# A change to a kernel

A Trainium2 kernel in raw Bass. Each change is traced through the code before it is run; then its result is given, and at the end why.

## The inputs

The reference program's inputs, by name, type and shape:

~~~text
x: float32 [10000, 512]
src: int32 [2500]
dst: int32 [2500]
edge_attr_8: float32 [2500, 8]
edge_weight: float32 [2500]
node_vec: float32 [10000]
L0_gnn_ln_g: float32 [512]
L0_gnn_ln_b: float32 [512]
L0_gnn_Wq: float32 [512, 512]
L0_gnn_bq: float32 [512]
L0_gnn_Wk: float32 [512, 512]
L0_gnn_bk: float32 [512]
L0_gnn_Wv: float32 [512, 512]
L0_gnn_bv: float32 [512]
L0_gnn_W1: float32 [512, 512]
L0_gnn_b1: float32 [512]
L0_gnn_W2: float32 [512, 512]
L0_gnn_b2: float32 [512]
L0_ffn_Wr: float32 [512, 4]
L0_ffn_br: float32 [4]
L0_ffn_Wgate: float32 [4, 512, 4]
L0_ffn_bgate: float32 [4, 4]
L0_ffn_W1: float32 [16, 512, 32]
L0_ffn_W3: float32 [16, 512, 32]
L0_ffn_W2: float32 [16, 32, 512]
L1_gnn_W0_1: float32 [512, 512]
L1_gnn_W1_1: float32 [512, 512]
L1_gnn_b1: float32 [512]
L1_gnn_W0_2: float32 [512, 512]
L1_gnn_W1_2: float32 [512, 512]
L1_gnn_b2: float32 [512]
L1_ffn_router_w: float32 [512, 8]
L1_ffn_w1: float32 [8, 512, 32]
L1_ffn_b1: float32 [8, 32]
L1_ffn_w2: float32 [8, 32, 512]
L1_ffn_b2: float32 [8, 512]
L1_ffn_gamma: float32 [8, 512]
L1_ffn_beta: float32 [8, 512]
~~~

## The kernel

This version passes the check below. Parts that the changes do not touch are left out, as marked.

~~~python
from contextlib import ExitStack
import concourse.bass as bass
from concourse import mybir
F32 = mybir.dt.float32
F32R = mybir.dt.float32r
BF16 = mybir.dt.bfloat16
I32 = mybir.dt.int32
ALU = mybir.AluOpType
ACT = mybir.ActivationFunctionType
X_AXIS = mybir.AxisListType.X
P = 128
D = 512
KC = D // P
N = 10000
NG = 20
T = 4
GR = T * P
NT = NG * T
NPAD = NG * GR
E = 2500
ET = 20
EG = ET // T
EP = ET * P
HEADS = 8
HD = D // HEADS
NO_SLOT = 1 << 20
REC_S = 12
REC_D = 4
EXPERTS0 = 16
XS = 4
# ... lines 31 to 36 left out
def ds(a, n):
    return bass.ds(a, n)
# ... lines 39 to 42 left out
def hold(eng):
    eng.nop(nofuse=True)
class Steps:
    def __init__(self, eng, sem, base=0):
        self.eng, self.sem, self.base, self.n = eng, sem, base, 0
# ... lines 48 to 51 left out
    def settle(self):
        self.eng.wait_ge(self.sem, self.base + self.n)
# ... lines 54 to 61 left out
    def sb(self, name, shape, dt=F32):
        return self.stack.enter_context(self.nc.sbuf_tensor(f"{self.tag}_{name}", shape, dt, side=self.side))
    def ps(self, name):
        return self.stack.enter_context(self.nc.psum_tensor(f"{self.tag}_{name}", [P, D], F32))
    def sem(self, name):
        self.sems.append(self.nc.alloc_semaphore(name=f"{self.tag}_{name}"))
        return self.sems[-1]
# ... lines 69 to 72 left out
def sort_phase(nc, a, k):
    with ExitStack() as stack:
        c = Core(nc, stack, "sort")
        raw = {x: c.sb(f"raw_{x}", [P, EP], I32) for x in "sd"}
        row = {x: c.sb(f"row_{x}", [P, EP]) for x in "sd"}
        col_i = {x: c.sb(f"col_i_{x}", [P, ET], I32) for x in "sd"}
# ... lines 79 to 81 left out
        middle = {x: c.sb(f"middle_{x}", [P, ET]) for x in "sd"}
        tri = c.sb("tri", [P, P])
        diag = {x: c.sb(f"diag_{x}", [P, ET, P]) for x in "sd"}
        mask = {e: c.sb(f"mask_{e}", [P, 4, EP], BF16) for e in ("dve", "act")}
        ones = c.sb("ones", [P, 1], BF16)
        one = c.sb("one", [1, 1])
        rank_row = {x: c.sb(f"rank_row_{x}", [1, EP]) for x in "sd"}
        rank = {x: c.sb(f"rank_{x}", [P, ET], I32) for x in "sd"}
# ... lines 90 to 96 stand in the diff
        rec_in, rec_made = c.sem("rec_in"), c.sem("rec_made")
        dve, act = c.sem("dve"), c.sem("act")
        mask_made = {e: c.sem(f"mask_made_{e}") for e in ("dve", "act")}
# ... lines 100 to 107 left out
        tails_made, stored, scattered = c.sem("tails_made"), c.sem("stored"), c.sem("scattered")
        block = stack.enter_context(nc.Block())
        @block.sync
        def _(sp):
            for x in "sd":
                sp.dma_start(raw[x][:], a[f"key_{x}"].broadcast_to([P, EP])).then_inc(keys_in, 16)
# ... lines 114 to 124 stand in the diff
            pool.memset(tri[:], 0.5).then_inc(tri_made, 1)
            pool.wait_ge(tri_made, 1)
# ... lines 127 to 132 stand in the diff
                               base=0, pattern=[[-1, P]], channel_multiplier=1).then_inc(tri_made, 1)
            r = Steps(pool, rec_made)
            r(pool.memset(rec["s"][:, :, 2 + HEADS:REC_S], 0))
# ... lines 136 to 144 left out
            for n, (x, out) in enumerate((("s", k.rec_s), ("d", k.rec_d))):
                pool.wait_ge(rank_made, n + 1)
                for t in range(ET):
                    pool.indirect_dma_start(out[:, :], bass.IndirectOffsetOnAxis(ap=rank[x][:, t:t + 1], axis=0),
                                            rec[x][:, t, :], None, bounds_check=EP - 1,
                                            oob_is_err=False).then_inc(scattered, 16)
            pool.wait_ge(scattered, 2 * ET * 16)
        def mask_pieces(j):
            return (0, j * P), (j * P + P, EP), (j * P, j * P + P)
        @block.vector
        def _(v):
# ... lines 156 to 163 left out
            for x in "sd":
                s(v.tensor_scalar(lower[x][:], col[x][:], -1.0, -0.5, ALU.mult, ALU.add))
                s(v.tensor_scalar(upper[x][:], col[x][:], -1.0, 0.5, ALU.mult, ALU.add))
                s(v.tensor_scalar(middle[x][:], col[x][:], -1.0, -0.25, ALU.mult, ALU.add))
# ... lines 168 to 173 left out
            def masks(x):
                for j in range(ET):
# ... lines 176 to 180 left out
                    before, after, own = mask_pieces(j)
# ... lines 182 to 206 left out
        def _(act_):
            act_.wait_ge(dve, 14)
            for x in "sd":
                for j in range(ET):
# ... lines 211 to 214 left out
                    before, after, own = mask_pieces(j)
# ... lines 216 to 223 left out
                    act_.activation(m[:, own[0]:own[1]], diag[x][:, j, :], ACT.Sign,
                                    bias=middle[x][:, j:j + 1]).then_inc(mask_made["act"], 1)
# ... lines 226 to 255 left out
def attention_phase(nc, a, k):
    with ExitStack() as stack:
# ... lines 258 to 263 left out
        bias = c.sb("bias", [P, 3, KC])
# ... lines 265 to 276 left out
        with ExitStack() as inner:
# ... lines 278 to 292 left out
            w12 = ci.sb("w12", [P, KC, D])
# ... lines 294 to 301 left out
            def _(sp):
                for x, t, w in (("s", k.rec_s, REC_S), ("d", k.rec_d, REC_D)):
                    sp.dma_start(rec[x][:], t[0:EP, :].rearrange("(t p) w -> p t w", p=P)).then_inc(recs_in, 16)
# ... lines 305 to 319 left out
                for x in "sd":
                    sp.dma_start(k.slot[x][:], k.slots[x].rearrange("(p n) o -> p (n o)", p=P)).then_inc(slots_in, 16)
                sp.wait_ge(slots_in, 32)
            @block.gpsimd
            def _(pool):
# ... lines 325 to 334 left out
                s.link(pool.affine_select(out=headsel[:], in_=headsel[:], compare_op=ALU.is_ge, fill=0.0, base=0,
                                          pattern=[[P, KC], [-HD, HEADS]], channel_multiplier=1))
                s.link(pool.affine_select(out=headsel[:], in_=headsel[:], compare_op=ALU.is_ge, fill=0.0, base=HD - 1,
                                          pattern=[[-P, KC], [HD, HEADS]], channel_multiplier=-1))
# ... lines 339 to 342 left out
                for n, x in enumerate("sd"):
                    pool.wait_ge(chain, 8 * (n + 1))
                    for t in range(ET):
                        pool.indirect_dma_start(k.slots[x][:, :],
                                                bass.IndirectOffsetOnAxis(ap=slot_at[x][:, t:t + 1], axis=0),
                                                own_place[:, t:t + 1], None, bounds_check=NPAD - 1,
                                                oob_is_err=False).then_inc(slots_out, 16)
            @block.vector
            def _(v):
# ... lines 352 to 381 left out
                for c4 in range(KC):
                    v.wait_ge(w12_done, c4 + 1)
                    v.tensor_copy(w12[:, c4, :], pw[c4 % 2][:]).then_inc(w_scaled, 1)
                v.wait_ge(hi_made, 4)
                v.tensor_tensor(lo["w12"][:], w12[:], hi["w12"][:].bitcast(F32), ALU.subtract).then_inc(split_done, 1)
# ... lines 387 to 390 left out
            def _(act_):
# ... lines 392 to 400 left out
                act_.activation(hi["w12"][:], w12[:], ACT.Copy).then_inc(hi_made, 1)
# ... lines 402 to 439 left out
def project_edges(nc, a, k, stack, hi, lo, bias, headsel, scores, value):
# ... lines 441 to 458 left out
    at_made = c.sem("at_made")
# ... lines 460 to 471 left out
    def gather(pool, g, x):
        n = "sd".index(x)
        pool.wait_ge(turned[x], 4 * g + 4)
        hold(pool)
        pool.tensor_copy(at[x][:], k.rec["s"][:, ds(4 * g, T), n]).then_inc(at_made, 1)
        pool.wait_ge(at_made, 3 * g + n + 1)
        hold(pool)
        for t in range(T):
            pool.indirect_dma_start(rows[x][:, t, :], None, a["x"][:, :],
                                    bass.IndirectOffsetOnAxis(ap=at[x][:, t:t + 1], axis=0),
                                    bounds_check=NPAD - 1, oob_is_err=False).then_inc(rows_in[x][t], 16)
# ... lines 483 to 513 left out
        var, mean = mv[x][:, :, 1], mv[x][:, :, 0]
# ... lines 515 to 693 left out
    stored = [c.sem(f"stored{n}") for n in range(2)]
# ... lines 695 to 784 left out
def chunks(source):
    return source.rearrange("(c p) n -> p c n", p=P)
def dense0_phase(nc, a, k):
    with ExitStack() as stack:
# ... lines 789 to 806 left out
        gain = c.sb("gain", [P, T])
        rbias = c.sb("rbias", [P, SETS * 4])
        before = c.sb("before", [P, 4, 4])
# ... lines 810 to 812 left out
        NS = T * SETS
# ... lines 814 to 832 left out
        at_made, val_made = c.sem("at_made"), c.sem("val_made")
# ... lines 834 to 853 left out
        def in_range(i, c_, ahead):
            return not isinstance(i, int) or 0 <= c_ + ahead < NG
# ... lines 856 to 905 left out
            def gather(g, t):
                if t == 0:
                    pool.wait_ge(x1_made, 4 * g + 4)
                    hold(pool)
                    pool.tensor_copy(at[:], k.slot["s"][:, ds(T * g, T)]).then_inc(at_made, 1)
                pool.tensor_tensor(val[:, t, :], k.b12[:], k.zeros[:], ALU.add).then_inc(val_made, 1)
                pool.wait_ge(val_made, 4 * g + t + 1)
                pool.wait_ge(at_made, g + 1)
                hold(pool)
                pool.indirect_dma_start(val[:, t, :], None, k.values[:, :],
                                        bass.IndirectOffsetOnAxis(ap=at[:, t:t + 1], axis=0),
                                        bounds_check=EP - 1, oob_is_err=False).then_inc(val_in[t], 16)
            def add(g, u, t):
                pool.wait_ge(x0_normed, 4 * g + t + 1)
                pool.wait_ge(val_in[t], 16 * g + 16)
                pool.tensor_tensor(x[u][:, t, :], x[u][:, t, :], val[:, t, :], ALU.add).then_inc(x1_made, 1)
# ... lines 922 to 984 left out
        def _(v):
# ... lines 986 to 1043 left out
            def back_end(g):
                v.wait_ge(pow_done[2], g + 1)
                v.tensor_tensor(shift[2][:], shift[2][:], rs[2][:], ALU.mult).then_inc(stats[2], 1)
                v.tensor_tensor(k.dev[:, ds(T * g, T)], ve[2][:], rs[2][:], ALU.mult).then_inc(dev_made, 1)
# ... lines 1048 to 1145 left out
        def _(act_):
# ... lines 1147 to 1149 left out
            def norm0(g, u, t):
                if t == 0:
                    act_.wait_ge(shift_made[0], 2 * g + 2)
                act_.activation(x[u][:, t, :], x[u][:, t, :], ACT.Identity, bias=shift[0][:, t:t + 1],
                                scale=gain[:, t:t + 1]).then_inc(x0_normed, 1)
            def norm1(g, u):
                act_.wait_ge(shift_made[1], g + 1)
                for t in range(T):
                    act_.wait_ge(turned, 4 * g + t + 1)
                    act_.activation(xf[:, t, :], x[u][:, t, :], ACT.Identity, bias=shift[1][:, t:t + 1],
                                    scale=rs[1][:, t:t + 1]).then_inc(x1_normed, 1)
# ... lines 1161 to 1164 left out
            def tanh(g, cc):
                act_.wait_ge(up_done, 4 * g + cc + 1)
                act_.wait_ge(hl_made, 4 * g + cc + 1)
                act_.activation(act_out[:, cc % 2, :], pa[cc % 2][:], ACT.Tanh, scale=0.5).then_inc(tanh_done, 1)
# ... lines 1169 to 1182 left out
            def finish(g, u, t):
                if t == 0:
                    act_.wait_ge(stats[2], 5 * g + 5)
                act_.wait_ge(y_out[t % 2], 32 * g + 16 * (t // 2) + 16)
                act_.activation(y[:, t % 2, :], x[u][:, t, :], ACT.Identity, bias=shift[2][:, t:t + 1],
                                scale=rs[2][:, t:t + 1]).then_inc(y_made, 1)
            def body(i, c_):
                g, n1 = i * XS + c_, (c_ + 1) % 2
                u, u1, u2 = (c_ - 1) % XS, (c_ + 1) % XS, (c_ + 2) % XS
                front, mid, behind = in_range(i, c_, 2), in_range(i, c_, 1), in_range(i, c_, -1)
# ... lines 1193 to 1245 left out
        def _(pe):
            pe.sem_inc(turned, 4)
            pe.sem_inc(down_done, 4)
            pe.sem_inc(mix_turned, 1)
# ... lines 1250 to 1297 left out
            def body(i, c_):
                g, n, n1 = i * XS + c_, c_ % 2, (c_ + 1) % 2
                mid = in_range(i, c_, 1)
# ... lines 1301 to 1335 left out
            logits(0, 0)
            turn_logits(0)
# ... lines 1338 to 1344 stand in the diff
        stage = [c.sb(f"stage{n}", [P, KC, D]) for n in range(len(jobs))]
        loaded = [c.sem(f"loaded{n}") for n in range(len(jobs))]
        weight_high, weight_low = c.sem("weight_high"), c.sem("weight_low")
        at = c.sb("at", [P, T], I32)
# ... lines 1349 to 1355 left out
        at_made = c.sem("at_made")
        rows_in = [c.sem(f"rows_in{t}") for t in range(T)]
# ... lines 1358 to 1363 stand in the diff
        def _(pool):
            with pool.Fori(0, EG) as g:
                pool.wait_ge(scaled, 4 * g + 4)
                hold(pool)
                pool.tensor_copy(at[:], k.rec["d"][:, ds(T * g, T), 0]).then_inc(at_made, 1)
                pool.tensor_copy(weights[:], k.rec["d"][:, ds(T * g, T), 2].bitcast(F32)).then_inc(at_made, 1)
                pool.wait_ge(at_made, 2 * g + 2)
                for t in range(T):
                    pool.wait_ge(turned, 4 * g + t + 1)
                    hold(pool)
                    pool.indirect_dma_start(rows[:, t, :], None, source[:, :],
                                            bass.IndirectOffsetOnAxis(ap=at[:, t:t + 1], axis=0),
                                            bounds_check=NPAD - 1, oob_is_err=False).then_inc(rows_in[t], 16)
            if beside:
                beside.constants(pool)
        def copy_row(act_, g, t):
            act_.wait_ge(done, 4 * g + t + 1 + 2)
            act_.wait_ge(stored[t % 2], 32 * g + 16 * (t // 2) + 16)
            act_.activation(out[:, t % 2, :], po[t % 2][:], ACT.Copy).then_inc(row_out, 1)
        @block.scalar
        def _(act_):
            act_.sem_inc(row_out, 2)
            act_.sem_inc(scaled, 4)
            def scale(g, t):
                act_.wait_ge(rows_in[t], 16 * g + 16)
                act_.wait_ge(at_made, 2 * g + 2)
                act_.activation(rows[:, t, :], rows[:, t, :], ACT.Copy, scale=weights[:, t:t + 1]).then_inc(scaled, 1)
# ... lines 1391 to 1406 left out
            def split_high(n):
                act_.wait_ge(loaded[n], 16)
                act_.activation(jobs[n][1][:], stage[n][:], ACT.Copy).then_inc(weight_high, 1)
# ... lines 1410 to 1421 left out
        def _(v):
            v.sem_inc(lo_made, 4)
# ... lines 1424 to 1431 left out
            with v.Fori(0, EG) as g:
                for t in range(T):
# ... lines 1434 to 1437 left out
                    for kc in range(KC):
                        own = slice(kc * P, kc * P + P)
# ... lines 1440 to 1447 left out
            v.wait_ge(weight_low, len(jobs))
            if beside:
                beside.arithmetic(v)
        @block.tensor
        def _(pe):
            pe.sem_inc(turned, 4)
            pe.sem_inc(done, 2)
            def turn(g, t):
                pe.wait_ge(scaled, 4 * g + t + 1 + 4)
                pe.wait_ge(summed, 4 * g + t - 1 + 4)
                for kc in range(KC):
                    own = slice(kc * P, kc * P + P)
                    last = pe.transpose(ptr[t % 2][:, own], rows[:, t, own], k.ident[:])
                last.then_inc(turned, 1)
            def product(g, t):
                pe.wait_ge(lo_made, 4 * g + t + 1 + 4)
                pe.wait_ge(row_out, 4 * g + t + 1)
                for kc in range(KC):
                    own = slice(kc * P, kc * P + P)
                    last = split3(pe, po[t % 2][:], (sh[:, t % 2, own], sl[:, t % 2, own]),
# ... lines 1468 to 1482 left out
            if beside:
                beside.products(pe)
        @block.sync
# ... lines 1486 to 1491 stand in the diff
                beside.loads(sp)
            with sp.Fori(0, EG) as g:
                for t in range(T):
                    sp.wait_ge(row_out, 4 * g + t + 3)
# ... lines 1496 to 1501 stand in the diff
        w = {n: [c.sb(f"{n}_{h}", [P, KC, D], F32R) for h in ("hi", "lo")] for n in ("w11", "w01", "w02")}
        messages(nc, k, "msg1", k.y, [(chunks(a[f"g_{n}"]), *w[n]) for n in ("w11", "w01", "w02")], k.message1)
        yin = c.sb("yin", [P, T, D])
        msg = c.sb("msg", [P, T, D])
        at = c.sb("at", [P, T], I32)
        diag = c.sb("diag", [P, NT])
        dg, dg2 = c.sb("dg", [P, T]), c.sb("dg2", [P, T])
        bias = [c.sb(f"bias{n}", [P, D]) for n in range(2)]
        yh, yl, hh, hl = (c.sb(n, [P, 2, D], F32R) for n in ("yh", "yl", "hh", "hl"))
        h = c.sb("h", [P, T, D])
        own = c.sb("own", [P, 2, D])
        pty, pth, p1, p2 = ([c.ps(f"{n}{i}") for i in range(2)] for n in ("pty", "pth", "p1", "p2"))
        consts = c.sem("consts")
        y_in, msg_in, h_out = ([c.sem(f"{n}{t}") for t in range(T)] for n in ("y_in", "msg_in", "h_out"))
        own_out = [c.sem(f"own_out{n}") for n in range(2)]
        added = c.sem("added")
        at_made, msg_made, dg_made = c.sem("at_made"), c.sem("msg_made"), c.sem("dg_made")
# ... lines 1519 to 1524 left out
        def _(sp):
            for t in range(T):
                sp.sem_inc(h_out[t], 16)
            for n in range(2):
                sp.sem_inc(own_out[n], 16)
            sp.dma_start(diag[:], a["diag"]).then_inc(consts, 16)
            for n in range(2):
                sp.dma_start(bias[n][:], a[f"g_b{n + 1}"].broadcast_to([P, D])).then_inc(consts, 16)
            def load(g, t):
                sp.wait_ge(y_turned, 4 * g + t + 1)
                sp.dma_start(yin[:, t, :], k.y[ds(g * GR + t * P, P), :]).then_inc(y_in[t], 16)
            def store_h(g, t):
                sp.wait_ge(h_made, 4 * g + t + 1)
                sp.dma_start(k.h[ds(g * GR + t * P, P), :], h[:, t, :]).then_inc(h_out[t], 16)
            def store_own(g, t):
                sp.wait_ge(own_made, 4 * g + t + 1 + 2)
                sp.dma_start(k.own[ds(g * GR + t * P, P), :], own[:, t % 2, :]).then_inc(own_out[t % 2], 16)
# ... lines 1542 to 1559 left out
        def _(pool):
            with pool.Fori(0, NG) as g:
                pool.wait_ge(summed, 4 * g + 4)
                hold(pool)
                pool.tensor_copy(at[:], k.slot["d"][:, ds(T * g, T)]).then_inc(at_made, 1)
                pool.memset(msg[:], 0.0).then_inc(msg_made, 1)
                pool.wait_ge(msg_made, g + 1)
                pool.wait_ge(at_made, g + 1)
                hold(pool)
                for t in range(T):
                    pool.indirect_dma_start(msg[:, t, :], None, k.message1[:, :],
                                            bass.IndirectOffsetOnAxis(ap=at[:, t:t + 1], axis=0),
                                            bounds_check=EP - 1, oob_is_err=False).then_inc(msg_in[t], 16)
# ... lines 1573 to 1581 left out
        def _(v):
            v.sem_inc(summed, 4)
            v.sem_inc(own_made, 2)
# ... lines 1585 to 1590 left out
            def step(g, t, behind=2, last=False):
# ... lines 1592 to 1598 left out
                v.wait_ge(msg_in[t], 16 * g + 16)
                v.wait_ge(h_out[t], 16 * g + 16)
                v.scalar_tensor_tensor(h[:, t, :], p1[t % 2][:], dg[:, t:t + 1], msg[:, t, :], ALU.mult, ALU.add)\
                 .then_inc(added, 1)
                v.wait_ge(added, 4 * g + t + 1)
                v.tensor_tensor(h[:, t, :], h[:, t, :], bias[0][:], ALU.add).then_inc(summed, 1)
            def group(g, first=False, last=False):
                for t in range(T):
                    if t == 0:
                        v.tensor_copy(dg[:], diag[:, ds(T * g, T)]).then_inc(dg_made, 1)
                        v.wait_ge(dg_made, 2 * g + 1)
                    step(g, t, t if first else 2, last and t == T - 1)
                    if t == 1:
                        v.wait_ge(own_made, 4 * g + 2)
                        hold(v)
                        v.tensor_copy(dg2[:], diag[:, ds(T * g, T)]).then_inc(dg_made, 1)
# ... lines 1615 to 1623 left out
            v.wait_ge(own_made, NT + 2)
        @block.scalar
        def _(act_):
# ... lines 1627 to 1629 left out
            def step(g, t, first=False, last=False):
# ... lines 1631 to 1637 left out
                act_.activation(h[:, t, :], h[:, t, :], ACT.Relu).then_inc(h_made, 1)
# ... lines 1639 to 1649 left out
        def _(pe):
            pe.sem_inc(y_turned, 4)
# ... lines 1652 to 1662 left out
            def turn_y(g, t, wait=True):
                pe.wait_ge(y_in[t], 16 * g + 16)
# ... lines 1665 to 1705 left out
def expert_weights(nc, a, k, c, ci, x):
# ... lines 1707 to 1720 left out
    mean = ci.sb("mean", [P, 2 * FC1 + 1])
# ... lines 1722 to 1732 left out
        ci.sem(n) for n in ("arrived", "chain", "consts", "turned", "gram_done", "square_done", "zeroed"))
# ... lines 1734 to 1736 left out
    def loads(sp):
        sp.dma_start(w1[:], chunks(a["f_w1"])).then_inc(arrived, 16)
        sp.dma_start(w2[:], chunks(a["f_w2"])).then_inc(arrived, 16)
# ... lines 1740 to 1753 left out
    def constants(pool):
# ... lines 1755 to 1758 left out
        def band(m, base, pattern, mult, width):
            s.link(pool.affine_select(out=m, in_=m, compare_op=ALU.is_ge, fill=0.0, base=base,
                                      pattern=pattern, channel_multiplier=mult))
            s.link(pool.affine_select(out=m, in_=m, compare_op=ALU.is_ge, fill=0.0, base=width - 1 - base,
                                      pattern=[[-q, n] for q, n in pattern], channel_multiplier=-mult))
# ... lines 1764 to 1769 left out
        s(pool.affine_select(out=x.earlier[:], in_=x.earlier[:], compare_op=ALU.is_gt, fill=0.0, base=0,
                             pattern=[[1, EXPERTS1], [-1, EXPERTS1]], channel_multiplier=0))
    def zeros(v):
# ... lines 1773 to 1786 left out
        for fc in range(FC1):
# ... lines 1788 to 1792 left out
        for fc in range(FC1):
# ... lines 1794 to 1796 left out
        for fc in range(FC1):
# ... lines 1798 to 1830 left out
        for fc in range(FC1):
# ... lines 1832 to 1846 left out
        for fc in range(FC1):
# ... lines 1848 to 1855 left out
    programs.loads, programs.zeros, programs.constants = loads, zeros, constants
    programs.arithmetic, programs.products = arithmetic, products
    return programs
def message2_phase(nc, a, k, keep):
    with ExitStack() as stack:
        c = Core(nc, stack, "m2")
# ... lines 1862 to 1877 stand in the diff
        hh, hl, qh, ql, ch, cl = (c.sb(n, [P, FC1, GR], F32R) for n in ("hh", "hl", "qh", "ql", "ch", "cl"))
        st, mv = c.sb("st", [P, T, 6]), c.sb("mv", [P, T, 2])
# ... lines 1880 to 1882 left out
        small_t = c.sb("small_t", [SMALL, GR])
# ... lines 1884 to 1893 left out
        coef_t = c.sb("coef_t", [48, GR], F32R)
        pu, pq = ([c.ps(f"{n}{i}") for i in range(2)] for n in ("pu", "pq"))
        ptr, psm, pb, px = (c.ps(n) for n in ("ptr", "psm", "pb", "px"))
        pox, po1 = [pu[0], pb, pq[0], pb], [pu[1], px, pq[1], px]
# ... lines 1898 to 1907 stand in the diff
        up_done, hid_made, hh_made, hl_made = (c.sem(n) for n in ("up_done", "hid_made", "hh_made", "hl_made"))
        cross_done, quad_made, qh_made, ql_made = (c.sem(n) for n in ("cross_done", "quad_made", "qh_made", "ql_made"))
# ... lines 1910 to 1912 left out
        ch_made, cl_made, x_done, one_done, mul_done, finished_low, finished_high = (
            c.sem(n) for n in ("ch_made", "cl_made", "x_done", "one_done", "mul_done", "finished_low", "finished_high"))
# ... lines 1915 to 1922 left out
        def in_range(i, c_, ahead):
            return not isinstance(i, int) or 0 <= c_ + ahead < NG
        @block.sync
# ... lines 1926 to 1939 stand in the diff
                    if t == 0:
                        sp.wait_ge(finished_low, g)
                    else:
                        sp.wait_ge(finished_high, 3 * (g - 1) + t)
                    sp.dma_start(out[ds((g - 1) * GR + t * P, P), :], xf[(c_ - 1) % XS][:, t, :])\
                      .then_inc(out_done[t], 16)
# ... lines 1946 to 1984 stand in the diff
            def power2(g):
                pool.wait_ge(vars_, NVAR * g + NVAR)
# ... lines 1987 to 1992 left out
            def finish(g, u, t):
                pool.wait_ge(mul_done, 8 * g + 2 * t + 2 + 16)
                pool.tensor_tensor(xf[u][:, t, :], x3[u][:, t, :], xf[u][:, t, :], ALU.add).then_inc(finished_high, 1)
            def body(i, c_):
                g, uz = i * XS + c_, (c_ - 1) % XS
                front, main, behind = in_range(i, c_, 2), in_range(i, c_, 0), in_range(i, c_, -1)
# ... lines 1999 to 2044 stand in the diff
                    act_.wait_ge(out_done[t], 16 * g + 16)
                    act_.activation(xf[u][:, t, :], x3[u][:, t, :], ACT.Identity, bias=shift[:, t:t + 1],
                                    scale=rs[:, t:t + 1]).then_inc(normed, 1)
# ... lines 2048 to 2051 left out
            def hidden(g, n, fc):
                act_.wait_ge(up_done, FC1 * g + fc + 1)
                act_.activation(hid[n][:, fc, :], pu[fc][:], ACT.Relu, bias=ex.b1[:, fc:fc + 1]).then_inc(hid_made, 1)
# ... lines 2055 to 2065 left out
            def body(i, c_):
                g, n, n1 = i * XS + c_, c_ % 2, (c_ + 1) % 2
                front, mid, main, behind = (in_range(i, c_, ahead) for ahead in (2, 1, 0, -1))
                if mid:
                    norm(g + 1, (c_ + 1) % XS)
                for fc in range(FC1):
                    if main:
                        hidden(g, n, fc)
# ... lines 2074 to 2086 stand in the diff
                        part(g - 1, fc, weighted, ch, scaled, ch_made)
                    if main:
                        part(g, fc, quad, qh, quad_made, qh_made)
                if main:
                    small_copy(g + 1)
                if mid:
                    softmax_exp(g + 1)
# ... lines 2094 to 2132 stand in the diff
                for t in range(T):
                    ins = v.bn_stats(st[:, t, :], x3[u][:, t, :])
                s.link(ins)
                hold(v)
# ... lines 2137 to 2141 left out
            def shifts(g, u):
                v.wait_ge(pow_done, g + 1)
                v.tensor_tensor(shift[:], shift[:], rs[:], ALU.mult).then_inc(shifted, 1)
                v.tensor_tensor(power_in[:], mv[:, :, 1], rs[:], ALU.mult).then_inc(shifted, 1)
                v.wait_ge(shifted, 3 * g + 2)
                v.tensor_tensor(msq[u][:], power_in[:], rs[:], ALU.mult).then_inc(shifted, 1)
# ... lines 2148 to 2214 left out
            def scale(g, n, fc):
                v.wait_ge(spread_done, FC1 * g + fc + 1)
                v.tensor_tensor(weighted[:, fc, :], hid[n][:, fc, :], pb[:], ALU.mult).then_inc(scaled, 1)
            def finish(g, u, t):
# ... lines 2219 to 2231 stand in the diff
                for t in range(2):
                    if mid:
                        low(g + 1, n1, t)
                for fc in range(FC1):
                    if behind:
                        scale(g - 1, n1, fc)
                    if mid:
                        low(g + 1, n1, 2 + fc)
# ... lines 2240 to 2250 stand in the diff
                    variance(g, n, c_ % XS)
                if behind:
# ... lines 2253 to 2259 stand in the diff
                    routing(g + 1, n1, {7: between})
                else:
# ... lines 2262 to 2277 stand in the diff
            routing(0, 0, {})
            bodies(v, body)
        @block.tensor
        def _(pe):
            pe.sem_inc(coef_turned, 1)
# ... lines 2283 to 2310 left out
            def up(g, n, fc):
                if fc == 0:
                    pe.wait_ge(mul_done, 8 * g + 2)
# ... lines 2314 to 2318 left out
            def cross(g, n, fc):
                if fc == 0:
                    pe.wait_ge(mul_done, 8 * g + 6)
# ... lines 2322 to 2329 left out
            def turn_coef(g):
                pe.wait_ge(coefs, NCOEF * g + NCOEF)
                pe.wait_ge(mul_done, 8 * g + 16)
# ... lines 2333 to 2342 left out
            def product(g, t, main):
# ... lines 2344 to 2348 left out
                if t == 3:
                    pe.wait_ge(mul_done, 8 * g + 4 + 16)
# ... lines 2351 to 2356 left out
            def body(i, c_):
                g, n, n1, u1 = i * XS + c_, c_ % 2, (c_ + 1) % 2, (c_ + 1) % XS
                mid, main, behind = (in_range(i, c_, ahead) for ahead in (1, 0, -1))
                for fc in range(FC1):
                    if main:
                        up(g, n, fc)
                    if behind and fc:
# ... lines 2364 to 2366 left out
                for fc in range(FC1):
# ... lines 2368 to 2371 left out
                    if behind:
# ... lines 2373 to 2380 left out
                if behind:
# ... lines 2382 to 2384 left out
                if behind:
# ... lines 2386 to 2394 left out
def program(nc, a, out):
    def dram(name, shape, dt=F32):
        return nc.dram_tensor(name, shape, dt).ap()
    with ExitStack() as stack:
        c = Core(nc, stack, "net")
# ... lines 2400 to 2406 stand in the diff
        k.slot = {x: c.sb(f"slot_{x}", [P, NT], I32) for x in "sd"}
        k.mean, k.dev = c.sb("mean", [P, NT]), c.sb("dev", [P, NT])
        with ExitStack() as edges:
            ce = Core(nc, edges, "edges")
            k.zeros, k.b12 = ce.sb("zeros", [P, D]), ce.sb("b12", [P, D])
            k.same = {x: ce.sb(f"same_{x}", [P, EP + 1], BF16) for x in "sd"}
            k.rec = {"s": ce.sb("rec_s", [P, ET, REC_S], I32), "d": ce.sb("rec_d", [P, ET, REC_D], I32)}
# ... lines 2414 to 2421 left out
def kernel(x, src, dst, edge_attr_8, edge_weight, node_vec, L0_gnn_ln_g, L0_gnn_ln_b, L0_gnn_Wq, L0_gnn_bq,
# ... lines 2423 to 2436 left out
    src, dst = padded(src, EP, N), padded(dst, EP, N)
    arrays = {
        "x": padded(x, NPAD, 0), "key_s": row(src), "key_d": row(dst), "col_s": column(src), "col_d": column(dst),
        "attr": column(padded(edge_attr_8, EP, 0)), "edge_w": column(padded(edge_weight, EP, 0)),
        "diag": column(padded(node_vec, NPAD, 0)),
# ... lines 2442 to 2464 left out
~~~

## The check

Each version is built for the chip and then run in the instruction-level simulator with its race detector on. The run must end, and the outputs must be finite and agree with the reference within bounds. A version can fail by a data race, a semaphore race, a deadlock, NaN or inf, wrong values, a read of memory that it has not written, or a refusal by the build. The simulator fills memory that was never written with NaN and refuses most reads of bytes that still belong to an earlier tile.

## Change 1, to the kernel above

~~~diff
--- before.py
+++ after.py
@@ -90,7 +90,8 @@
         rec = {"s": c.sb("rec_s", [P, ET, REC_S], I32), "d": c.sb("rec_d", [P, ET, REC_D], I32)}
         attr = c.sb("attr", [P, ET, HEADS])
         edge_w = c.sb("edge_w", [P, ET])
-        no_slot = c.sb("no_slot", [P, NPAD // P], I32)
+        no_slot = c.sb("no_slot", [1, REC_S], I32)
+        empty_row = c.sb("empty_row", [P, NT], I32)
         counts = [c.ps(f"counts{n}") for n in range(EP // D)]
         rank_cols = c.ps("rank_cols")
         keys_in, tri_made = c.sem("keys_in"), c.sem("tri_made")
@@ -114,11 +115,11 @@
                 sp.dma_start(col_i[x][:], a[f"col_{x}"]).then_inc(keys_in, 16)
             sp.dma_start(attr[:], a["attr"]).then_inc(rec_in, 16)
             sp.dma_start(edge_w[:], a["edge_w"]).then_inc(rec_in, 16)
-            sp.wait_ge(tails_made, 1)
+            sp.wait_ge(tails_made, 2)
             sp.dma_start(k.rec_s[EP:EP + 1, :], no_slot[0:1, 0:REC_S]).then_inc(stored, 16)
             sp.dma_start(k.rec_d[EP:EP + 1, :], no_slot[0:1, 0:REC_D]).then_inc(stored, 16)
             for x in "sd":
-                sp.dma_start(k.slots[x].rearrange("(p n) o -> p (n o)", p=P), no_slot[:]).then_inc(stored, 16)
+                sp.dma_start(k.slots[x].rearrange("(p n) o -> p (n o)", p=P), empty_row[:]).then_inc(stored, 16)
             sp.wait_ge(stored, 16 * 4)
         @block.gpsimd
         def _(pool):
@@ -127,6 +128,7 @@
             pool.affine_select(out=tri[:], in_=tri[:], compare_op=ALU.is_gt, fill=0.0, base=0,
                                pattern=[[1, P]], channel_multiplier=-1).then_inc(tri_made, 1)
             pool.memset(no_slot[:], NO_SLOT).then_inc(tails_made, 1)
+            pool.iota(empty_row[:], pattern=[[0, NT]], base=EP, channel_multiplier=1).then_inc(tails_made, 1)
             pool.memset(k.ident[:], 0.0).then_inc(tri_made, 1)
             pool.wait_ge(tri_made, 3)
             pool.affine_select(out=k.ident[:], in_=k.ident[:], compare_op=ALU.not_equal, fill=1.0,
@@ -1338,7 +1340,7 @@
             for n in range(3):
                 pe.wait_ge(weight_low[n], 1)
             bodies(pe, body)
-def messages(nc, k, tag, source, jobs, table, beside=None):
+def messages(nc, k, tag, source, jobs, table, beside=None, empty_rows=False):
     with ExitStack() as stack:
         c = Core(nc, stack, tag)
         weight = jobs[0][1:]
@@ -1358,6 +1360,7 @@
         scaled, turned, summed, hi_made, lo_made, done, row_out = (
             c.sem(n) for n in ("scaled", "turned", "summed", "hi_made", "lo_made", "done", "row_out"))
         stored = [c.sem(f"stored{n}") for n in range(2)]
+        zero_rows = c.sem("zero_rows")
         block = stack.enter_context(nc.Block())
         same = k.same["d"]
         @block.gpsimd
@@ -1486,6 +1489,8 @@
         def _(sp):
             sp.sem_inc(stored[0], 16)
             sp.sem_inc(stored[1], 16)
+            if empty_rows:
+                sp.dma_start(table[EP:EP + P, :], k.zeros[:]).then_inc(zero_rows, 16)
             for n, (source_, _, _) in enumerate(jobs):
                 sp.dma_start(stage[n][:], source_).then_inc(loaded[n], 16)
             if beside:
@@ -1496,6 +1501,8 @@
                     sp.dma_start(table[ds(g * GR + t * P, P), :], out[:, t % 2, :]).then_inc(stored[t % 2], 16)
             for n in range(2):
                 sp.wait_ge(stored[n], 16 + 16 * ET // 2)
+            if empty_rows:
+                sp.wait_ge(zero_rows, 16)
 def conv_phase(nc, a, k):
     with ExitStack() as stack:
         c = Core(nc, stack, "conv")
@@ -1862,16 +1869,17 @@
         w12 = [c.sb(f"w12_{h}", [P, KC, D], F32R) for h in ("hi", "lo")]
         ex = Experts()
         beside = expert_weights(nc, a, k, Core(nc, keep, "ex", side="right"), c, ex)
-        messages(nc, k, "msg2", k.h, [(chunks(a["g_w12"]), *w12)], k.message2, beside)
+        messages(nc, k, "msg2", k.h, [(chunks(a["g_w12"]), *w12)], k.message2, beside, empty_rows=True)
     return ex
 def dense1_phase(nc, a, k, ex, out):
     with ExitStack() as stack:
         c = Core(nc, stack, "d1")
         x3 = [c.sb(f"x3{n}", [P, T, D]) for n in range(XS)]
         xf = [c.sb(f"xf{n}", [P, T, D]) for n in range(XS)]
-        own, msg = (c.sb(n, [P, T, D]) for n in ("own", "msg"))
+        own = [c.sb(f"own{n}", [P, T, D]) for n in range(2)]
         at = c.sb("at", [P, T], I32)
-        gain, middle = c.sb("gain", [P, T]), c.sb("middle", [P, T])
+        gain = c.sb("gain", [P, T])
+        middle = [c.sb(f"middle{n}", [P, T]) for n in range(XS)]
         xh, xl = ([c.sb(f"{n}{i}", [P, KC, GR], F32R) for i in range(2)] for n in ("xh", "xl"))
         hid = [c.sb(f"hid{n}", [P, FC1, GR]) for n in range(2)]
         quad, weighted = c.sb("quad", [P, FC1, GR]), c.sb("weighted", [P, FC1, GR])
@@ -1898,10 +1906,9 @@
         NSTAT, NCOEF, NVAR, NROUTE, EXP_STEP = 4, 9, 7, 13, 3
         consts = c.sem("consts")
         y_in = [[c.sem(f"y_in{u}{t}") for t in range(T)] for u in range(XS)]
-        own_in, msg_in, out_done = ([c.sem(f"{n}{t}") for t in range(T)] for n in ("own_in", "msg_in", "out_done"))
-        at_made, msg_made, added, relu_done, halved_low, halved_high, affine = (
-            c.sem(n) for n in ("at_made", "msg_made", "added", "relu_done", "halved_low", "halved_high",
-                                   "affine"))
+        own_in = [[c.sem(f"own_in{n}{t}") for t in range(T)] for n in range(2)]
+        msg_in, out_done = ([c.sem(f"{n}{t}") for t in range(T)] for n in ("msg_in", "out_done"))
+        at_made, relu_done, halved = (c.sem(n) for n in ("at_made", "relu_done", "halved"))
         gains, stats, pow_done, shifted, normed = (c.sem(n) for n in ("gains", "stats", "pow_done", "shifted", "normed"))
         turned, xh_made, xl_made = (c.sem(n) for n in ("turned", "xh_made", "xl_made"))
         small_done, small_out, small_turned = (c.sem(n) for n in ("small_done", "small_out", "small_turned"))
@@ -1926,14 +1933,14 @@
         def _(sp):
             def load_y(g, u, t):
                 sp.dma_start(x3[u][:, t, :], k.y[ds(g * GR + t * P, P), :]).then_inc(y_in[u][t], 16)
-            def load_own(g, t):
-                sp.wait_ge(added, 4 * g + t + 1)
-                sp.dma_start(own[:, t, :], k.own[ds(g * GR + t * P, P), :]).then_inc(own_in[t], 16)
+            def load_own(g, n, t):
+                sp.wait_ge(halved, 4 * g + t + 1)
+                sp.dma_start(own[n][:, t, :], k.own[ds(g * GR + t * P, P), :]).then_inc(own_in[n][t], 16)
             def body(i, c_):
                 g = i * XS + c_
                 if in_range(i, c_, 3):
                     for t in range(T):
-                        load_own(g + 3, t)
+                        load_own(g + 3, (c_ + 1) % 2, t)
                 if not in_range(i, c_, -1):
                     return
                 for t in range(T):
@@ -1946,39 +1953,32 @@
                     if in_range(i, c_, 3):
                         load_y(g + 3, (c_ - 1) % XS, t)
             for t in range(T):
-                load_own(0, t)
+                load_own(0, 0, t)
             for g in range(XS):
                 for t in range(T):
                     load_y(g, g, t)
             for g in (1, 2):
                 for t in range(T):
-                    load_own(g, t)
+                    load_own(g, g % 2, t)
             bodies(sp, body)
             for t in range(T):
                 sp.wait_ge(out_done[t], 16 * XS + 16 * NG)
         @block.gpsimd
         def _(pool):
-            def gather(g):
-                pool.wait_ge(halved_low, 2 * g + 2)
-                pool.wait_ge(halved_high, 2 * g + 2)
+            def gather(i, c_):
+                g, n = i * XS + c_, c_ % 2
+                if in_range(i, c_, -1):
+                    for t in range(T):
+                        pool.wait_ge(msg_in[t], 16 * g)
                 hold(pool)
                 pool.tensor_copy(at[:], k.slot["d"][:, ds(T * g, T)]).then_inc(at_made, 1)
-                pool.memset(msg[:], 0.0).then_inc(msg_made, 1)
-                pool.wait_ge(msg_made, g + 1)
                 pool.wait_ge(at_made, g + 1)
-                hold(pool)
-                for t in range(T):
-                    pool.indirect_dma_start(msg[:, t, :], None, k.message2[:, :],
+                for t in range(T):
+                    pool.wait_ge(own_in[n][t], i * 32 + 16 * (c_ // 2 + 1))
+                    hold(pool)
+                    pool.indirect_dma_start(own[n][:, t, :], None, k.message2[:, :],
                                             bass.IndirectOffsetOnAxis(ap=at[:, t:t + 1], axis=0),
-                                            bounds_check=EP - 1, oob_is_err=False).then_inc(msg_in[t], 16)
-            def add(g, t):
-                pool.wait_ge(own_in[t], 16 * g + 16)
-                pool.wait_ge(msg_in[t], 16 * g + 16)
-                pool.tensor_tensor(msg[:, t, :], msg[:, t, :], own[:, t, :], ALU.add).then_inc(added, 1)
-            def sum_(g, u, t):
-                pool.wait_ge(relu_done, 4 * g + t + 1)
-                pool.wait_ge(affine, 4 * g + t + 1)
-                pool.tensor_tensor(x3[u][:, t, :], x3[u][:, t, :], msg[:, t, :], ALU.add).then_inc(halved_low, 1)
+                                            bounds_check=EP + P - 1, compute_op=ALU.add).then_inc(msg_in[t], 16)
             def power(g):
                 pool.wait_ge(stats, NSTAT * g + 4)
                 pool.tensor_tensor(rs[:], ve[:], k.half_neg[:, 0:T], ALU.pow).then_inc(pow_done, 1)
@@ -1999,46 +1999,31 @@
                 for fc in range(FC1):
                     if main:
                         low(g, fc, hid[c_ % 2], hh, hl, hh_made, hl_made)
-                for t in range(2):
-                    if front:
-                        sum_(g + 2, (c_ + 2) % XS, t)
                 for fc in range(FC1):
                     if behind:
                         low(g - 1, fc, weighted, ch, cl, ch_made, cl_made)
                     if main:
                         low(g, fc, quad, qh, ql, qh_made, ql_made)
                 if in_range(i, c_, 3):
-                    gather(g + 3)
+                    gather(i, c_ + 3)
                 if front:
                     power(g + 2)
                 if main:
                     power2(g)
-                for t in range(T):
-                    if in_range(i, c_, 3):
-                        add(g + 3, t)
-                    if behind and t < 3:
-                        finish(g - 1, uz, t + 1)
-            pool.sem_inc(added, 4)
-            pool.sem_inc(halved_low, 2)
+                if behind:
+                    for t in range(1, T):
+                        finish(g - 1, uz, t)
             for g in range(3):
-                gather(g)
-                for t in range(T):
-                    add(g, t)
+                gather(0, g)
                 if g < 2:
-                    for t in range(2):
-                        sum_(g, g, t)
                     power(g)
             bodies(pool, body)
         @block.scalar
         def _(act_):
-            def halves(i, c_, t):
-                g, u = i * XS + c_, c_ % XS
-                act_.wait_ge(added, 4 * g + t + 1 + 4)
-                act_.activation(msg[:, t, :], msg[:, t, :], ACT.Relu, scale=0.5).then_inc(relu_done, 1)
-                act_.wait_ge(y_in[u][t], i * 16 + 16 * (c_ // XS + 1))
-                act_.wait_ge(gains, 2 * g + 2)
-                act_.activation(x3[u][:, t, :], x3[u][:, t, :], ACT.Identity, bias=middle[:, t:t + 1],
-                                scale=gain[:, t:t + 1]).then_inc(affine, 1)
+            def half(i, c_, t):
+                g, n = i * XS + c_, c_ % 2
+                act_.wait_ge(msg_in[t], 16 * g + 16)
+                act_.activation(own[n][:, t, :], own[n][:, t, :], ACT.Relu, scale=0.5).then_inc(relu_done, 1)
             def norm(g, u):
                 act_.wait_ge(shifted, 3 * g + 1)
                 for t in range(T):
@@ -2074,13 +2059,13 @@
                     if mid:
                         high(g + 1, n1, fc)
                     if front:
-                        halves(i, c_ + 2, fc)
+                        half(i, c_ + 2, fc)
                 if behind:
                     act_.wait_ge(coef_turned, g + 1)
                     act_.activation(coef_t[:], px[0:48, :], ACT.Copy).then_inc(coef_out, 1)
                 for fc in range(FC1):
                     if front:
-                        halves(i, c_ + 2, 2 + fc)
+                        half(i, c_ + 2, 2 + fc)
                     if mid:
                         high(g + 1, n1, 2 + fc)
                     if behind:
@@ -2094,39 +2079,44 @@
             for t in range(T):
                 act_.sem_inc(out_done[t], 16 * XS)
             for t in range(T):
-                halves(0, 0, t)
+                half(0, 0, t)
             norm(0, 0)
             for t in range(T):
                 high(0, 0, t)
             for t in range(T):
-                halves(0, 1, t)
+                half(0, 1, t)
             small_copy(0)
             softmax_exp(0)
             bodies(act_, body)
         @block.vector
         def _(v):
-            v.sem_inc(halved_high, 2)
+            v.sem_inc(halved, 8)
             v.sem_inc(mul_done, 16)
             v.memset(parts[:, :, 48:P].bitcast(F32), 0.0).then_inc(consts, 1)
             for n in range(2):
                 v.memset(place[:, n, :], float(n)).then_inc(consts, 1)
             v.wait_ge(consts, 3)
-            def gains_of(i, c_):
+            def gains_of(i, c_, later=False):
                 g = i * XS + c_
-                if in_range(i, c_, -1):
-                    v.wait_ge(affine, 4 * g)
+                v.wait_ge(halved, 4 * g + 8)
+                if later:
+                    v.wait_ge(mul_done, 8 * g - 8)
                 hold(v)
                 v.tensor_scalar(gain[:], k.dev[:, ds(T * g, T)], 0.5, None, ALU.add).then_inc(gains, 1)
-                v.tensor_copy(middle[:], k.mean[:, ds(T * g, T)]).then_inc(gains, 1)
-            def sum_(g, u, t):
+                v.tensor_copy(middle[c_ % XS][:], k.mean[:, ds(T * g, T)]).then_inc(gains, 1)
+            def sum_(i, c_, t):
+                g, n, u = i * XS + c_, c_ % 2, c_ % XS
+                if t == 0:
+                    v.wait_ge(gains, 2 * g + 2)
+                v.wait_ge(y_in[u][t], i * 16 + 16 * (c_ // XS + 1))
                 v.wait_ge(relu_done, 4 * g + t + 1)
-                v.wait_ge(affine, 4 * g + t + 1)
-                v.tensor_tensor(x3[u][:, t, :], x3[u][:, t, :], msg[:, t, :], ALU.add).then_inc(halved_high, 1)
+                hold(v)
+                v.scalar_tensor_tensor(x3[u][:, t, :], x3[u][:, t, :], gain[:, t:t + 1], own[n][:, t, :],
+                                       ALU.mult, ALU.add).then_inc(halved, 1)
             def statistics(i, c_):
                 g, u = i * XS + c_, c_ % XS
                 s = Steps(v, stats, NSTAT * g)
-                v.wait_ge(halved_low, 2 * g + 2 + 2)
-                v.wait_ge(halved_high, 2 * g + 2 + 2)
+                v.wait_ge(halved, 4 * g + 4 + 8)
                 if in_range(i, c_, -1):
                     v.wait_ge(normed, 4 * g)
                 hold(v)
@@ -2219,13 +2209,14 @@
                 v.wait_ge(x_done, 4 * g + t + 1)
                 v.tensor_tensor(xf[u][:, t, :], xf[u][:, t, :], pox[t][:], ALU.mult).then_inc(mul_done, 1)
                 v.wait_ge(one_done, 4 * g + t + 1)
-                v.tensor_tensor(x3[u][:, t, :], x3[u][:, t, :], po1[t][:], ALU.add).then_inc(mul_done, 1)
+                v.scalar_tensor_tensor(x3[u][:, t, :], x3[u][:, t, :], middle[u][:, t:t + 1], po1[t][:],
+                                       ALU.add, ALU.add).then_inc(mul_done, 1)
                 if t == 0:
                     v.wait_ge(mul_done, 8 * g + 2 * t + 2 + 16)
                     v.tensor_tensor(xf[u][:, t, :], x3[u][:, t, :], xf[u][:, t, :], ALU.add).then_inc(finished_low, 1)
             def body(i, c_):
                 g, n, n1 = i * XS + c_, c_ % 2, (c_ + 1) % 2
-                u2, uz = (c_ + 2) % XS, (c_ - 1) % XS
+                uz = (c_ - 1) % XS
                 front, mid, main, behind = (in_range(i, c_, ahead) for ahead in (2, 1, 0, -1))
                 if behind:
                     coefficients(g - 1, n1)
@@ -2240,11 +2231,10 @@
                     if main:
                         quadratic(g, n, fc)
                     if front:
-                        sum_(g + 2, u2, 2 + fc)
+                        sum_(i, c_ + 2, 2 * fc)
+                        sum_(i, c_ + 2, 2 * fc + 1)
                 if front:
                     statistics(i, c_ + 2)
-                if in_range(i, c_, 3):
-                    gains_of(i, c_ + 3)
                 if behind:
                     finish(g - 1, uz, 0)
                 if main:
@@ -2253,7 +2243,7 @@
                     finish(g - 1, uz, 1)
                 def between():
                     if front:
-                        shifts(g + 2, u2)
+                        shifts(g + 2, (c_ + 2) % XS)
                     if behind:
                         finish(g - 1, uz, 2)
                 if mid:
@@ -2262,16 +2252,18 @@
                     between()
                 if behind:
                     finish(g - 1, uz, 3)
+                if in_range(i, c_, 3):
+                    gains_of(i, c_ + 3, True)
             gains_of(0, 0)
-            for t in range(2, T):
+            for t in range(T):
                 sum_(0, 0, t)
             statistics(0, 0)
             gains_of(0, 1)
             shifts(0, 0)
             for t in range(T):
                 low(0, 0, t)
-            for t in range(2, T):
-                sum_(1, 1, t)
+            for t in range(T):
+                sum_(0, 1, t)
             statistics(0, 1)
             gains_of(0, 2)
             shifts(1, 1)
@@ -2400,7 +2392,8 @@
         k = Tables()
         k.rec_s, k.rec_d = dram("rec_s", [EP + 1, REC_S], I32), dram("rec_d", [EP + 1, REC_D], I32)
         k.slots = {x: dram(f"slots_{x}", [NPAD, 1], I32) for x in "sd"}
-        k.values, k.message1, k.message2 = (dram(n, [EP, D]) for n in ("values", "message1", "message2"))
+        k.values, k.message1 = (dram(n, [EP, D]) for n in ("values", "message1"))
+        k.message2 = dram("message2", [EP + P, D])
         k.y, k.h, k.own = (dram(n, [NPAD, D]) for n in ("y", "h", "own"))
         k.ident, k.ones = c.sb("ident", [P, P]), c.sb("ones", [P, P])
         k.half_neg = c.sb("half_neg", [P, 32])
~~~

### Trace

1. Hunks in order.
- `no_slot` shrinks to [1, 12]; new `empty_row` [128, 80] I32.
- SP waits `tails_made` ≥ 2; `k.slots` is filled from `empty_row`.
- Pool iota writes `empty_row` = 2560 + p.
- `messages` gains `empty_rows` and `zero_rows`, stores `k.zeros` into `table[EP:EP + P]` and waits for it; msg2 passes True.
- dense1: `msg` goes, `own` is doubled, `middle` has four tiles; semaphores `own_in[n][t]`, `halved`.
- SP `load_own(g, n, t)` waits on `halved`.
- Pool `gather` adds into `own[n]` by DMA; `add` and `sum_` go.
- ACT `halves` becomes `half`.
- DVE `gains_of`, `sum_`, `statistics`, `finish` change; `gains_of` moves to the end of the body.
- `k.message2` becomes [2688, 512].

2. Sort phase. The memset and the iota each add 1 to `tails_made`; SP waits for 2 before all four stores. The stores read `no_slot[0:1, 0:12]` and `[0:1, 0:4]`, inside [1, 12]. `empty_row` has NT = 80 = NPAD // P columns, so the shape matches.

3. Does the new fill break other readers of `k.slot`? Empty entries now hold 2560..2687. The dense0 gather from `k.values` and the conv gather from `k.message1` keep `bounds_check=EP - 1, oob_is_err=False`; 2560 > 2559, so those entries are still skipped. In dense1 the bound is 2687 and the table has 2688 rows: in range.

4. Who writes rows 2560..2687 of `k.message2`? The msg2 store of `k.zeros` [128, 512], finished by `sp.wait_ge(zero_rows, 16)` inside that block. dense0 reads `k.zeros` as an SBUF operand. It is allocated in the `edges` stack beside `k.same` and `k.rec`, which `messages` itself reads, so it is alive in msg2. The lines that write it are left out. The loop's stores cover rows below 5·512 = 2560 and do not overlap.

5. `halved` counts. It starts at 8; `sum_` of group g, tile t brings it to 8 + 4g + t + 1. `load_own(g, n, t)` waits 4g + t + 1 = 8 + 4(g−2) + t + 1, the sum of group g−2, the last reader of that buffer. g = 0, 1 pass on the seed; g = 2, t = 0 waits 9, which is `sum_(0,0,0)`; g = 19, t = 3 waits 80 = sum of (17, 3). The buffer index (c_+1) % 2 equals (c_+3) % 2. That sum itself waited `relu_done`, so the ACT write of g−2 is also behind.

6. `own_in[n][t]`. Loads into buffer n come every second group, so group g needs 16·(g//2 + 1). The wait is i·32 + 16·(c_//2 + 1) with g = 4i + c_: g = 0 gives 16, g = 2 gives 32, (i=0, c_=7) g = 7 gives 64 = 16·4, (i=3, c_=7) g = 19 gives 160. Could a later load fill the count? Load g+2 waits for sum g, which follows relu g and gather g, so no.

7. The accumulating gather. The Trainium skill, "DMA: Bandwidth & Descriptors", allows accumulate only from GpSimd and warns that an accumulating DMA must wait for the earlier DMA on the same bytes; the wait of step 6 does that. Its warning on repeated destination indices concerns scatters; here each destination partition is named once.

8. `at` reuse. The old waits on `halved_low` and `halved_high` and the memset go. Now `pool.wait_ge(msg_in[t], 16 * g)` for all t precedes the copy: all four gathers of g−1 are complete. For `gather(0, 0)` `in_range(0, 0, -1)` is false and nothing came before. The copy is waited with `at_made` ≥ g + 1.

9. `msg_in[t]` now has ACT as a waiter: `act_.wait_ge(msg_in[t], 16 * g + 16)`. Which increments can meet it? Gather g brings `msg_in[t]` to 16g + 16, and gather g+1 adds the next 16. Gather g+1 is issued after Pool saw 16(g+1), so the value passes exactly through 16g + 16 and the data is landed. Is the next increment ordered behind ACT's wait? Prologue: Pool runs `gather(0,0)`, `power(0)`, `gather(0,1)`. `power(0)` waits `stats` ≥ 4, which follows `halved` ≥ 12, hence all four `half(0,0,t)`. The same holds for g = 1 before `gather(0,2)`.

10. The body. Pool in body c_ issues `gather(g + 3)` before `power(g + 2)`. ACT runs `half(g + 2, t)` in the same body: t = 0, 1 in the first fc loop, t = 2, 3 in the second. Gather g+3 waits own load g+3, which waits only sum g+1. Before it Pool runs `low(g, fc, quad, ...)`, waiting `qh_made`, which ACT's `part(g, fc, quad, ...)` increments after `half(g+2, 2 + fc)` in the same fc trip. `sum_(2*fc)`, `sum_(2*fc+1)` and `half(2 + fc)` cover four tiles only for FC1 = 2, so the last `part` follows all four waits. With `main` true whenever a gather is issued, the increment is ordered behind ACT's waits, given that `low` waits `qh_made` (its lines are left out). This closes.

11. `relu_done` is incremented once per `half`, in order t = 0..3; `sum_` waits 4g + t + 1. DVE at fc = 0 needs halves 0, 1; at fc = 1, after `quadratic(g, n, 1)`, halves 2, 3. ACT's `half(g+2, 3)` comes after `part(g, 0, quad)` and `part(g−1, 0, weighted)`, which need DVE's `quadratic` and `scale` of fc = 0, both earlier than the fc = 1 sums. No cycle appears.

12. `gain`. `gains_of(g)` waits `halved` ≥ 4g + 8, all sums of g−1, before overwriting; `sum_` at t = 0 waits `gains` ≥ 2g + 2. `gains_of(0,2)` serves body 0; body c_ ends with g+3. Both tensor inputs and the pointer scalar start at partition 0.

13. `middle[u]`. Group G overwrites the tile read by `finish(G−4)`. `mul_done` starts at 16 and `finish(f, t)` ends at 16 + 8f + 2t + 2; for f = G−4, t = 3 that is 8G − 8, the wait written. Body c_ runs `finish(g−1, uz, 3)` just before, with G = g + 3. For G = 3 the wait is 16, the seed. The reader `finish(G)` comes bodies after the `gains` wait.

14. `x3[u]`. `y_in` wait i·16 + 16·(c_//4 + 1): (0,2) gives 16, (0,4) gives 32, (0,19) gives 80, matching five loads per slot. `statistics` waits 4g + 12, all four sums. ACT `norm` follows through `shifted`.

15. Values. Before: x3 = y·gain + middle + relu(½(msg + own)). Now `middle`, constant along each row, is added in `finish`. A per-row constant leaves the variance and the normalised row unchanged. `shifts` uses `mv[:, :, 1]` and `rs`; the lines using the mean are left out, and `shift` is the mean term that cancels. The new `finish` op has one PSUM input, `po1[t]`, and fp32 SBUF operands, which is legal. SBUF grows by 48 bytes per partition in data.

16. No printed line gives a certain fault. The riskiest new access is the accumulating gather into `own[n]`, closed by `pool.wait_ge(own_in[n][t], i * 32 + 16 * (c_ // 2 + 1))` and by the `halved` wait in `load_own`. Next is the `msg_in` ordering of step 10. The forecast is a pass.

Verdict before the run: it passes the check (chance of passing: 70 in 100).

### Result

The version passed the check. It also gave the right result on a Trainium2 chip.

## Why change 1 passed

A near version failed with a data race:

~~~text
RaceCondition: Single-core race (core 0)
WRITE(d1_middle0) without proper synchronization with prior op READ(d1_middle0) which is DVE instruction #3012, but this WRITE is only synchronized with DVE instructions through #3010.
[cut]
~~~

From that version to this one:

~~~diff
--- before.py
+++ after.py
@@ -2097,7 +2097,9 @@
                 v.memset(place[:, n, :], float(n)).then_inc(consts, 1)
             v.wait_ge(consts, 3)
-            def gains_of(i, c_):
+            def gains_of(i, c_, later=False):
                 g = i * XS + c_
                 v.wait_ge(halved, 4 * g + 8)
+                if later:
+                    v.wait_ge(mul_done, 8 * g - 8)
                 hold(v)
                 v.tensor_scalar(gain[:], k.dev[:, ds(T * g, T)], 0.5, None, ALU.add).then_inc(gains, 1)
@@ -2252,5 +2254,5 @@
                     finish(g - 1, uz, 3)
                 if in_range(i, c_, 3):
-                    gains_of(i, c_ + 3)
+                    gains_of(i, c_ + 3, True)
             gains_of(0, 0)
             for t in range(T):
~~~

The tightest spot is the reuse of `middle[u]`. The change gives it a VectorE reader, the `scalar_tensor_tensor` in `finish` that takes `middle[u][:, t:t + 1]`, and moves the VectorE writer `gains_of(i, c_ + 3, True)` directly behind `finish(g - 1, uz, 3)`. Both use slot (c_ − 1) % 4 = (c_ + 3) % 4. In the earlier kernel ScalarE read `middle`, and `v.wait_ge(affine, 4 * g)` held the copy back; that wait is gone.

The near version kept only `v.wait_ge(halved, 4 * g + 8)`, which orders the sums, not `finish`. Its message gives the rule: the write to `d1_middle0` needs a wait covering the read #3012 on the same engine, and it was covered only through #3010. `middle0` is first rewritten by group 4 in body 1, after `finish(0, 0, 3)`; #3012 is likely that call's second instruction.

`v.wait_ge(mul_done, 8 * g - 8)` closes it. `mul_done` starts at 16 and each `finish` adds 2, so group 0 ends at 16 + 8 = 24 = 8·4 − 8, and that last increment sits on the reading instruction. The Trainium skill, "VectorE: DVE Perf Modes", measures stale same-engine read-after-write. The near version on a chip: not run.

The trace in hindsight. Step 13 decided it: it paired `gains_of` with `finish(G−4)` and recounted 16 + 8f + 2t + 2 = 8G − 8, the wait that the near version lacked. Steps 4, 10 and 15 rested on left-out lines: the writer of `k.zeros`, the waits in `low`, the use of the mean in `shift`. Step 10 also inferred FC1 = 2 from the tile count. The run settles these: no unwritten read, no semaphore race on `msg_in[t]`, values within bounds. The accumulating gather of step 7 builds, and the chip result was right. Step 16 named that gather as the riskiest access, whereas the near version's fault lay at `middle`.

To carry over. When a change moves the read of a rotating tile onto the engine that also refills it, find the last read of the old contents and check that a semaphore wait covering that read, or an explicit drain, stands before the refill. The race detector does not accept program order on VectorE in its place.
